# A change to a kernel

A Trainium2 kernel in Tile for eight cores. Each change is traced through the code before it is run; then its result is given, and at the end why.

## The inputs

From the reference program:

~~~python
kernel_name = 'mk_xattn_ffn_d1_seqx_r4_f50d2b'
~~~

The reference program's inputs, by name, type and shape, before any split over the cores:

~~~text
x: bfloat16 [8, 256, 512]
ctx_2048: bfloat16 [8, 256, 512]
mask_Bx1x2048_fk1: bfloat16 [8, 1, 512]
L0_xattn_Wq: bfloat16 [256, 256]
L0_xattn_bq: bfloat16 [256]
L0_xattn_Wk: bfloat16 [256, 256]
L0_xattn_bk: bfloat16 [256]
L0_xattn_Wv: bfloat16 [256, 256]
L0_xattn_bv: bfloat16 [256]
L0_ffn_gate_w: bfloat16 [8, 512]
L0_ffn_w1: bfloat16 [8, 704, 512]
L0_ffn_w2: bfloat16 [8, 512, 352]
~~~

## The kernel

This version passes the check below.

~~~python
from collections import deque
import numpy as np
import ml_dtypes
from concourse import bass, mybir
F32 = mybir.dt.float32
F32R = mybir.dt.float32r
BF = mybir.dt.bfloat16
I32 = mybir.dt.int32
AF = mybir.ActivationFunctionType
ALU = mybir.AluOpType
AX = mybir.AxisListType
NE = 8
CAP = 56
IOFF = (0, 128, 224)
def input_shard_spec():
    ax = ("core_a", "core_b", "hbm")
    return {"x": (ax, None, None), "ctx_2048": (ax, None, None), "mask_Bx1x2048_fk1": (ax, None, None)}
def kernel(tc, ins, outs):
    nc = tc.nc
    V, A, G, T = nc.vector, nc.scalar, nc.gpsimd, nc.tensor
    x, ctx, mask = ins["x"], ins["ctx_2048"], ins["mask_Bx1x2048_fk1"]
    Wq, Wk, Wv = ins["L0_xattn_Wq"], ins["L0_xattn_Wk"], ins["L0_xattn_Wv"]
    bq, bk, bv = ins["L0_xattn_bq"], ins["L0_xattn_bk"], ins["L0_xattn_bv"]
    gw, w1, w2 = ins["L0_ffn_gate_w"], ins["L0_ffn_w1"], ins["L0_ffn_w2"]
    out = outs[0]
    cst = np.zeros((128, 128 + 128 + CAP), np.float32)
    cst[:, 0:128] = np.eye(128)
    cst[:, 128:256] = np.triu(np.ones((128, 128)), 1)
    cst[:, 256:] = np.arange(1, CAP + 1)[None, :]
    cst_d = nc.inline_tensor(cst.astype(ml_dtypes.bfloat16), name="c_bf")
    cf = np.zeros((128, 140), np.float32)
    cf[:, 0:128] = np.eye(128)
    cf[:, 132:140] = np.arange(128)[:, None] // 16 == np.arange(8)[None, :]
    cf[:, 128:132] = (np.arange(128)[:, None] // 16) % 4 == np.arange(4)[None, :]
    cf_d = nc.inline_tensor(cf, name="c_f32")
    with (
        tc.sbuf_pool(name="const", bufs=1) as cp,
        tc.sbuf_pool(name="work", bufs=2) as wp,
        tc.sbuf_pool(name="ffn", bufs=3) as fp,
        tc.psum_pool(name="ps_av", bufs=1) as ps_av,
        tc.psum_pool(name="ps_m", bufs=1) as ps_m,
        tc.psum_pool(name="ps_gu", bufs=2) as ps_gu,
        tc.manual_schedule(engines={mybir.EngineType.PE, mybir.EngineType.Activation, mybir.EngineType.DVE, mybir.EngineType.Pool}),
    ):
        ep_open = tc.sbuf_pool(name="exp", bufs=14)
        ep = ep_open.__enter__()
        sc_open = tc.psum_pool(name="ps_sc", bufs=2)
        ps_sc = sc_open.__enter__()
        ps_l = None
        def ct(shape, dt, name):
            return cp.tile(shape, dt, name=name)
        cs = ct([128, 2, 512], BF, "cs")
        xs = ct([128, 2, 512], BF, "xs")
        nc.sync.dma_start(out=xs[:, 0, :], in_=x[0, 0:128, :])
        nc.scalar.dma_start(out=xs[:, 1, :], in_=x[0, 128:256, :])
        nc.scalar.dma_start(out=cs[:], in_=ctx[0].rearrange("(k p) t -> p k t", p=128))
        wT = {}
        for nm, w in (("k", Wk), ("q", Wq), ("v", Wv)):
            wT[nm] = ct([128, 2, 256], BF, "wT" + nm)
            nc.sync.dma_start_transpose(out=wT[nm][:], in_=w[:, :])
        junk = ct([128, 256], BF, "junk")
        V.memset(junk[:], 0.0)
        gws = ct([8, 512], BF, "gws")
        bb = ct([128, 2, 2], BF, "bb")
        mT = ct([128, 4], BF, "mT")
        cfs = ct([128, 140], F32, "cfs")
        with nc.allow_non_contiguous_dma("tiny"):
            nc.gpsimd.dma_start(out=bb[:, 1, :], in_=bk.rearrange("(k p) -> p k", p=128))
            nc.gpsimd.dma_start(out=bb[:, 0, :], in_=bq.rearrange("(k p) -> p k", p=128))
        nc.gpsimd.dma_start(out=cfs[:], in_=cf_d[:, :])
        with nc.allow_non_contiguous_dma("tiny"):
            nc.gpsimd.dma_start(out=mT[:], in_=mask[0].rearrange("o (k p) -> p (o k)", p=128))
        nc.scalar.dma_start(out=gws[:], in_=gw[:, :])
        ident32, hm, hm8 = cfs[:, 0:128], cfs[:, 128:132], cfs[:, 132:140]
        bvB = ct([128, 256], BF, "bvB")
        nc.gpsimd.dma_start(out=bvB[:], in_=bv.rearrange("(o c) -> o c", o=1).broadcast_to([128, 256]))
        cb = ct([128, 256 + CAP], BF, "cb")
        nc.gpsimd.dma_start(out=cb[:], in_=cst_d[:, :])
        ident, utri, iota1 = cb[:, 0:128], cb[:, 128:256], cb[:, 256 : 256 + CAP]
        ident32r = ct([128, 128], F32R, "ident32r")
        xT = ct([128, 4, 256], BF, "xT")
        nc.sync.dma_start_transpose(out=xT[:], in_=x[0])
        w1f = w1.rearrange("e o h -> (e o) h")
        w2f = w2.rearrange("e h i -> (e h) i")
        w1A = ct([128, 4, 4, 1408], BF, "w1A")
        w1P = [w1A[:, p] for p in range(4)]
        w2A = ct([128, 4, 3, 1024], BF, "w2A")
        w2P = [w2A[:, p] for p in range(4)]
        for p in range(4):
            nc.sync.dma_start_transpose(out=w1P[p], in_=w1f[1408 * p : 1408 * p + 1408, :])
            nc.sync.dma_start_transpose(out=w2P[p][:, 0:2, :], in_=w2f[1024 * p : 1024 * p + 1024, 0:256])
            nc.sync.dma_start_transpose(out=w2P[p][:, 2:3, :], in_=w2f[1024 * p : 1024 * p + 1024, 224:352])
        wps = ps_av.tile([128, 512], F32, name="wps", tag="av")
        for _ in range(18):
            T.matmul(wps[:, 0:256], lhsT=junk[:, 0:128], rhs=junk[:], start=True, stop=True)
        tw = ct([1, 1], F32, "tw")
        V.memset(tw[:], 1.0)
        tw2 = ct([1, 1], F32, "tw2")
        A.activation(out=tw2[:], in_=tw[:], func=AF.Exp)
        mhalf = ct([128, 2], F32, "mhalf")
        V.memset(mhalf[:], -0.5)
        vaug = ct([128, 4, 16, 32], BF, "vaug")
        V.memset(vaug[:, 0:2], 0.0)
        st = ct([128, 2, 6], F32, "st")
        mv = ct([128, 2, 2], F32, "mv")
        for k in range(2):
            V.bn_stats(out=st[:, k, :], in_=xs[:, k, :])
        for k in range(2):
            V.bn_aggr(out=mv[:, k, :], in_=st[:, k, :])
        rs = ct([128, 2], F32, "rs")
        V.tensor_scalar_add(out=rs[:], in0=mv[:, :, 1], scalar1=1e-5)
        G.tensor_tensor(out=rs[:], in0=rs[:], in1=mhalf[:], op=ALU.pow)
        G.memset(vaug[:, 2:4, :, 17:32], 0.0)
        xn = ct([128, 2, 512], BF, "xn")
        for k in range(2):
            V.tensor_scalar(out=xn[:, k, :], in0=xs[:, k, :], scalar1=mv[:, k, 0:1], scalar2=rs[:, k : k + 1],
                            op0=ALU.subtract, op1=ALU.mult)
        bcol = ct([128, 2, 2], F32, "bcol")
        V.tensor_copy(out=bcol[:], in_=bb[:])
        bm0 = ct([128, 1], F32, "bm0")
        V.tensor_tensor(out=bm0[:], in0=bcol[:, 0, 0:1], in1=hm[:, 0:1], op=ALU.mult)
        def pad_rows(p):
            G.memset(w2P[p][0:32, 2, :], 0.0)
        kT = [ct([128, 512], BF, f"kT{b}") for b in range(2)]
        qf = [None, ct([128, 512], BF, "qf")]
        qz = [[ct([128, 512], BF, f"qz{b}_{j}") for j in range(4)] for b in range(2)]
        qps = []
        def project(b, i):
            nm, src = (("q", xn), ("k", cs))[i]
            ps = ps_gu.tile([128, 512], F32, name="proj", tag="gu")
            for k in range(2):
                T.matmul(ps[:], lhsT=wT[nm][:, k, 128 * b : 128 * b + 128], rhs=src[:, k, :], start=(k == 0), stop=(k == 1))
            bc = bcol[:, i, b : b + 1]
            if i:
                if b == 0:
                    A.activation(out=kT[b][:], in_=ps[:], func=AF.Identity, bias=bc)
                else:
                    V.tensor_scalar_add(out=kT[b][:], in0=ps[:], scalar1=bc)
            elif b == 0:
                A.activation(out=qz[b][0][:, 0:256], in_=ps[:, 0:256], func=AF.Identity, bias=bm0[:], scale=hm[:, 0:1])
                V.tensor_scalar(out=qz[b][0][:, 256:], in0=ps[:, 256:], scalar1=bc, scalar2=hm[:, 0:1], op0=ALU.add, op1=ALU.mult)
                qps.append(ps)
            else:
                V.tensor_scalar_add(out=qf[b][:], in0=ps[:], scalar1=bc)
        def split_heads(b, j):
            if b:
                V.tensor_scalar(out=qz[b][j][:], in0=qf[b][:], scalar1=hm[:, j : j + 1], scalar2=None, op0=ALU.mult)
            else:
                V.tensor_scalar(out=qz[b][j][:], in0=qps[0][:], scalar1=bcol[:, 0, 0:1], scalar2=hm[:, j : j + 1], op0=ALU.add, op1=ALU.mult)
        project(0, 1)
        project(0, 0)
        wps2 = ps_m.tile([128, 512], F32, name="wps2", tag="m")
        for _ in range(10):
            T.matmul(wps2[:, 0:256], lhsT=junk[:, 0:128], rhs=junk[:], start=True, stop=True)
        split_heads(0, 1)
        mTf = ct([128, 4], F32, "mTf")
        V.tensor_copy(out=mTf[:], in_=mT[:])
        V.tensor_copy(out=ident32r[:], in_=ident32)
        bvm = ct([128, 4, 256], BF, "bvm")
        def make_v(s):
            ps = (ps_m, ps_gu)[s % 2].tile([128, 512], F32, name="vps", tag=("m", "gu")[s % 2])
            V.tensor_scalar(out=bvm[:, s, :], in0=bvB[:], scalar1=mTf[:, s : s + 1], scalar2=None, op0=ALU.mult)
            G.tensor_copy(out=vaug[:, s, :, 16:17], in_=mT[:, s : s + 1].unsqueeze(1).broadcast_to([128, 16, 1]))
            for k in range(2):
                T.matmul(ps[:, 0:256], lhsT=cs[:, k, 128 * s : 128 * s + 128], rhs=wT["v"][:, k, :], start=(k == 0), stop=(k == 1))
            V.scalar_tensor_tensor(out=vaug[:, s, :, 0:16], in0=ps[:, 0:256].rearrange("p (h d) -> p h d", d=16),
                                   scalar=mTf[:, s : s + 1],
                                   in1=bvm[:, s, :].rearrange("p (h d) -> p h d", d=16), op0=ALU.mult, op1=ALU.add)
        es = {}
        def score(k, pr):
            g, s = divmod(k, 4)
            b, j = g // 2, 2 * (g % 2) + pr
            sc = ps_sc.tile([128, 2, 512], F32, name="sc", tag="sc")
            for i in range(2):
                T.matmul(sc[:, i, :], lhsT=kT[b][64 * i : 64 * i + 64, 128 * s : 128 * s + 128],
                         rhs=qz[b][j][64 * i : 64 * i + 64, :], start=True, stop=True)
            e = ep.tile([128, 2, 512], BF, name="e", tag="e")
            A.activation(out=e[:], in_=sc[:], func=AF.Exp, scale=0.25)
            es[k, pr] = e
        xTr = ct([128, 4, 256], F32R, "xTr")
        at = [ct([128, 4, 128], F32R, f"at{p}") for p in range(2)]
        dens = ct([128, 4, 4, 4], F32, "dens")
        avs = {}
        def attend(k):
            g, s = divmod(k, 4)
            b, u = divmod(g, 2)
            if s == 0:
                avs[g] = ps_av.tile([128, 512], F32, name="av", tag="av")
            av = avs[g]
            for pr in range(2):
                for i in range(2):
                    o = 32 * (2 * i + pr)
                    T.matmul(av[o : o + 32, :], lhsT=vaug[:, s, 8 * b + 2 * u + pr + 4 * i, :], rhs=es[k, pr][:, i, :],
                             start=(s == 0), stop=(s == 3))
            if s == 3:
                ao = wp.tile([128, 512], F32R, name="ao")
                if calm[0]:
                    A.copy(out=ao[:, 0:256], in_=av[:, 0:256])
                    V.tensor_copy(out=ao[:, 256:], in_=av[:, 256:])
                else:
                    V.tensor_copy(out=ao[:], in_=av[:])
                avs[g] = ao
        def turn(g):
            b, u = divmod(g, 2)
            ao = avs[g]
            tp = ps_av.tile([128, 512], F32, name="tp", tag="av")
            for t in range(4):
                T.transpose(tp[:, 128 * t : 128 * t + 128].bitcast(F32R), ao[:, 128 * t : 128 * t + 128], ident32r[:])
            dn = dens[:, g]
            V.tensor_scalar_max(out=dn, in0=tp[:].rearrange("p (t j d) -> p t j d", t=4, j=4)[:, :, :, 16], scalar1=1e-30)
            rd = wp.tile([128, 4, 4], F32, name="rd")
            V.reciprocal(out=rd[:], in_=dn)
            V.tensor_tensor(out=rd[:], in0=rd[:], in1=mTf[:].unsqueeze(2).broadcast_to([128, 4, 4]), op=ALU.mult)
            tv = tp[:].rearrange("p (m r d) -> p m r d", m=8, r=2)[:, :, :, 0:16]
            own = at[b][:].rearrange("p t (i c) -> p (t i) c", i=2)[:, :, 32 * u : 32 * u + 32]
            V.tensor_tensor(out=own.rearrange("p m (r d) -> p m r d", r=2), in0=tv,
                            in1=rd[:].rearrange("p t (i r) -> p (t i) r", i=2).unsqueeze(3).broadcast_to([128, 8, 2, 16]), op=ALU.mult)
        gT = ct([128, 4, 8], F32R, "gT")
        gc = ct([8, 512], F32, "gc")
        def make_gate():
            G.tensor_copy(out=xTr[:], in_=xT[:])
            gst = ct([8, 6], F32, "gst")
            gmv = ct([8, 2], F32, "gmv")
            V.bn_stats(out=gst[:], in_=gws[:])
            V.bn_aggr(out=gmv[:], in_=gst[:])
            V.tensor_scalar(out=gc[:], in0=gws[:], scalar1=gmv[:, 0:1], scalar2=None, op0=ALU.subtract)
        def turn_gate():
            gps = ps_m.tile([128, 512], F32, name="gps", tag="m")
            for k in range(4):
                T.transpose(gps[:, 8 * k : 8 * k + 8], gc[:, 128 * k : 128 * k + 128], ident32[0:8, 0:8])
            V.tensor_copy(out=gT[:], in_=gps[:, 0:32].rearrange("p (k e) -> p k e", k=4))
        lgx = ct([128, 2, 8], F32, "lgx")
        def gate_x(p):
            ps = ps_gu.tile([128, 512], F32, name="lgx", tag="gu")
            for k in range(4):
                T.matmul(ps[:, 0:8], lhsT=xTr[:, k, 128 * p : 128 * p + 128], rhs=gT[:, k, :], start=(k == 0), stop=(k == 3))
            V.tensor_copy(out=lgx[:, p, :], in_=ps[:, 0:8])
        ovf = ct([128, 2, 8], BF, "ovf")
        ones = ct([128, 128], BF, "ones")
        G.memset(ones[:], 1.0)
        bad = ct([1, 16], F32, "bad")
        bads = ct([1, 8, 16], F32, "bads")
        alarm = ct([1, 1], I32, "alarm")
        NC = 80
        group = [list(range(8))]
        told = []
        def check():
            good = ct([128, NC], BF, "good")
            hi = ct([128, 64], BF, "hi")
            dn = dens[:].rearrange("p a b c -> p (a b c)")
            G.tensor_scalar(out=hi[:], in0=dn, scalar1=1e18, scalar2=None, op0=ALU.is_le)
            G.tensor_scalar(out=good[:, 0:64], in0=dn, scalar1=1e-18, scalar2=None, op0=ALU.is_ge)
            G.tensor_tensor(out=good[:, 0:64], in0=good[:, 0:64], in1=hi[:], op=ALU.mult)
            G.tensor_scalar(out=good[:, 64:80], in0=ovf[:].rearrange("p a e -> p (a e)"), scalar1=float(CAP), scalar2=None, op0=ALU.is_le)
            told.append(good)
        def tell():
            good = told.pop()
            tot = ps_av.tile([128, 512], F32, name="tot", tag="av")
            T.matmul(tot[:, 0:NC], lhsT=ones[:], rhs=good[:], start=True, stop=True)
            cnt = ct([1, 1], F32, "cnt")
            V.reduce_sum(out=cnt[:], in_=tot[0:1, 0:NC], axis=AX.X)
            V.tensor_scalar(out=bad[:], in0=cnt[:].broadcast_to([1, 16]), scalar1=128.0 * NC - 0.5, scalar2=None, op0=ALU.is_lt)
            told.append(tc.collective(replica_groups=group, shared_outs=[bads[:]], sems=1))
            cc = told[0].__enter__()
            told.append(cc)
            told.append(cc.remote_dma_broadcast_einops(bads[:], bad[:], remote_sem=cc.sems[0], repeat="R p f -> S p R f"))
        def heard():
            block, cc, inc = told
            cc.wait_inc(cc.sems[0], inc, acquire=[bads[:]])
            block.__exit__(None, None, None)
            V.reduce_max(out=alarm[:], in_=bads[:].rearrange("p r f -> p (r f)"), axis=AX.X)
        def alarm_flag():
            return nc.values_load(alarm[0:1, 0:1], min_val=0, max_val=1)
        every = [[ct([128, 8, 256], BF, f"every{p}{h}") for h in range(2)] for p in range(2)]
        def ship(p, h, zz):
            e = every[p][h]
            with tc.collective(replica_groups=group, shared_outs=[e[:]], sems=1) as cc:
                inc = cc.remote_dma_broadcast_einops(e[:], zz, remote_sem=cc.sems[0], repeat="R p f -> S p R f")
                cc.wait_inc(cc.sems[0], inc, acquire=[e[:]])
            nc.sync.dma_start(out=out[:, 128 * p : 128 * p + 128, 256 * h : 256 * h + 256].rearrange("r p f -> p r f"), in_=e[:])
        def redo(flag):
            ep_open.__exit__(None, None, None)
            rp_open = tc.sbuf_pool(name="redo", bufs=1)
            rp = rp_open.__enter__()
            def rt(shape, dt, name):
                return rp.tile(shape, dt, name=name)
            with tc.If(flag > 0):
                mk = rt([128, 512], F32, "mk")
                off = rt([128, 512], F32, "off")
                mps = ps_l.tile([128, 512], F32, name="mps", tag="l")
                for c in range(4):
                    T.matmul(mps[:, 128 * c : 128 * c + 128], lhsT=mT[:, c : c + 1].broadcast_to([128, 128]), rhs=ident, start=True, stop=True)
                V.tensor_copy(out=mk[:], in_=mps[:])
                V.tensor_scalar(out=off[:], in0=mk[:], scalar1=-1.0, scalar2=1e6, op0=ALU.add, op1=ALU.mult)
                atf = rt([128, 2, 4, 128], F32R, "atf")
                qs = rt([128, 2, 512], BF, "qs")
                ks = rt([128, 2, 512], BF, "ks")
                for b in range(2):
                    V.tensor_copy(out=ks[:, b, :], in_=kT[b][:])
                    V.tensor_copy(out=qs[:, b, :], in_=qz[b][0][:])
                    for j in range(1, 4):
                        V.tensor_tensor(out=qs[:, b, :], in0=qs[:, b, :], in1=qz[b][j][:], op=ALU.add)
                with tc.For_i(0, 2) as b:
                    with tc.For_i(0, 8) as h:
                        qh = rp.tile([128, 512], BF, name="qh")
                        V.tensor_scalar(out=qh[:], in0=qs[:, bass.ds(b, 1), :].rearrange("p o t -> p (o t)"),
                                        scalar1=hm8[:, bass.ds(h, 1)], scalar2=None, op0=ALU.mult)
                        for t in range(4):
                            ss = ps_l.tile([128, 512], F32, name="ss", tag="l")
                            T.matmul(ss[:], lhsT=qh[:, 128 * t : 128 * t + 128], rhs=ks[:, bass.ds(b, 1), :].rearrange("p o t -> p (o t)"),
                                     start=True, stop=True)
                            d = rp.tile([128, 512], F32, name="d")
                            V.scalar_tensor_tensor(out=d[:], in0=ss[:], scalar=0.25, in1=mk[:], op0=ALU.mult, op1=ALU.mult)
                            V.tensor_tensor(out=d[:], in0=d[:], in1=off[:], op=ALU.add)
                            top = rp.tile([128, 1], F32, name="top")
                            V.reduce_max(out=top[:], in_=d[:], axis=AX.X)
                            V.tensor_scalar(out=top[:], in0=top[:], scalar1=-1.0, scalar2=None, op0=ALU.mult)
                            ex = rp.tile([128, 512], BF, name="ex")
                            A.activation(out=ex[:], in_=d[:], func=AF.Exp, bias=top[:])
                            ept = ps_l.tile([128, 512], F32, name="ept", tag="l")[:, :].bitcast(BF)
                            for c in range(4):
                                T.transpose(ept[:, 128 * c : 128 * c + 128], ex[:, 128 * c : 128 * c + 128], ident)
                            exT = rp.tile([128, 4, 128], BF, name="exT")
                            V.tensor_copy(out=exT[:], in_=ept[:, 0:512].rearrange("p (c t) -> p c t", c=4))
                            avf = ps_l.tile([128, 512], F32, name="avf", tag="l")
                            for c in range(4):
                                T.matmul(avf[:, 0:32], lhsT=exT[:, c, :], rhs=vaug[:, c, bass.ds(8 * b + h, 1), :].rearrange("p o d -> p (o d)"),
                                         start=(c == 0), stop=(c == 3))
                            rf = rp.tile([128, 1], F32, name="rf")
                            V.tensor_scalar_max(out=rf[:], in0=avf[:, 16:17], scalar1=1e-30)
                            V.reciprocal(out=rf[:], in_=rf[:])
                            V.tensor_scalar(out=atf[:, bass.ds(b, 1), t, bass.ds(16 * h, 16)].rearrange("p o d -> p (o d)"), in0=avf[:, 0:16],
                                            scalar1=rf[:], scalar2=mTf[:, t : t + 1], op0=ALU.mult, op1=ALU.mult)
                zf = rt([128, 2, 512], F32, "zf")
                cwf = rt([128, 2, 8], F32, "cwf")
                xbT = rt([128, 2, 4, 128], BF, "xbT")
                for p in range(2):
                    lf = ps_l.tile([128, 512], F32, name="lf", tag="l")
                    yf = ps_l.tile([128, 512], F32, name="yf", tag="l")
                    for k in range(4):
                        T.matmul(lf[:, 0:8], lhsT=xTr[:, k, 128 * p : 128 * p + 128], rhs=gT[:, k, :], start=(k == 0), stop=False)
                    for k in range(4):
                        T.matmul(lf[:, 0:8], lhsT=atf[:, p, k, :], rhs=gT[:, k, :], start=False, stop=(k == 3))
                    for k in range(4):
                        T.transpose(yf[:, 128 * k : 128 * k + 128].bitcast(F32R), atf[:, p, k, :], ident32r[:])
                    lgf = rp.tile([128, 8], F32, name="lgf")
                    V.tensor_copy(out=lgf[:], in_=lf[:, 0:8])
                    mf = rp.tile([128, 8], F32, name="mf")
                    V.max(out=mf[:], in_=lgf[:])
                    sf = rp.tile([128, 8], F32, name="sf")
                    V.tensor_scalar(out=sf[:], in0=lgf[:], scalar1=mf[:, 1:2], scalar2=None, op0=ALU.is_ge)
                    V.tensor_tensor(out=zf[:, p, :], in0=yf[:], in1=xs[:, p, :], op=ALU.add)
                    bsf = rp.tile([128, 6], F32, name="bsf")
                    bmf = rp.tile([128, 2], F32, name="bmf")
                    V.bn_stats(out=bsf[:], in_=zf[:, p, :])
                    V.bn_aggr(out=bmf[:], in_=bsf[:])
                    r = rp.tile([128, 1], F32, name="rsf")
                    V.tensor_scalar_add(out=r[:], in0=bmf[:, 1:2], scalar1=1e-5)
                    G.tensor_tensor(out=r[:], in0=r[:], in1=mhalf[:, 0:1], op=ALU.pow)
                    nf = rp.tile([128, 1], F32, name="nf")
                    V.tensor_scalar(out=nf[:], in0=mf[:, 0:1], scalar1=r[:], scalar2=-1.0, op0=ALU.mult, op1=ALU.mult)
                    cf_ = cwf[:, p, :]
                    A.activation(out=cf_, in_=lgf[:], func=AF.Exp, bias=nf[:], scale=r[:])
                    V.tensor_tensor(out=cf_, in0=cf_, in1=sf[:], op=ALU.mult)
                    uf = rp.tile([128, 1], F32, name="uf")
                    V.reduce_sum(out=uf[:], in_=cf_, axis=AX.X)
                    V.reciprocal(out=uf[:], in_=uf[:])
                    V.tensor_scalar(out=cf_, in0=cf_, scalar1=uf[:], scalar2=0.5, op0=ALU.mult, op1=ALU.mult)
                    xf = rp.tile([128, 512], BF, name="xf")
                    V.tensor_scalar(out=xf[:], in0=zf[:, p, :], scalar1=bmf[:, 0:1], scalar2=r[:], op0=ALU.subtract, op1=ALU.mult)
                    xp = ps_l.tile([128, 512], F32, name="xp", tag="l")[:, :].bitcast(BF)
                    for k in range(4):
                        T.transpose(xp[:, 128 * k : 128 * k + 128], xf[:, 128 * k : 128 * k + 128], ident)
                    V.tensor_copy(out=xbT[:, p], in_=xp[:, 0:512].rearrange("p (k t) -> p k t", k=4))
                with tc.For_i(0, 4) as q:
                    with tc.For_i(0, 2) as p:
                        with tc.For_i(0, 2) as ee:
                            gf = [ps_l.tile([128, 512], F32, name=f"gf{h}", tag="l") for h in range(2)]
                            for h in range(2):
                                for k in range(4):
                                    T.matmul(gf[h][:, 0:352], lhsT=xbT[:, bass.ds(p, 1), k, :].rearrange("p o t -> p (o t)"),
                                             rhs=w1A[:, bass.ds(q, 1), k, bass.ds(704 * ee + 352 * h, 352)].rearrange("p o t -> p (o t)"), start=(k == 0), stop=(k == 3))
                            tf = rp.tile([128, 352], F32, name="tf")
                            A.activation(out=tf[:], in_=gf[0][:, 0:352], func=AF.Tanh, scale=0.5)
                            V.scalar_tensor_tensor(out=tf[:], in0=tf[:], scalar=1.0, in1=gf[0][:, 0:352], op0=ALU.add, op1=ALU.mult)
                            af = rp.tile([128, 352], BF, name="af")
                            V.tensor_tensor(out=af[:], in0=tf[:], in1=gf[1][:, 0:352], op=ALU.mult)
                            ap = ps_l.tile([128, 512], F32, name="ap", tag="l")[:, :].bitcast(BF)
                            for i in range(3):
                                T.transpose(ap[:, 128 * i : 128 * i + 128], af[:, IOFF[i] : IOFF[i] + 128], ident)
                            aT = rp.tile([128, 3, 128], BF, name="aT")
                            V.tensor_copy(out=aT[:], in_=ap[:, 0:384].rearrange("p (i t) -> p i t", i=3))
                            yq = ps_l.tile([128, 512], F32, name="yq", tag="l")
                            for i in range(3):
                                T.matmul(yq[:], lhsT=aT[:, i, :], rhs=w2A[:, bass.ds(q, 1), i, bass.ds(512 * ee, 512)].rearrange("p o t -> p (o t)"), start=(i == 0), stop=(i == 2))
                            zs = zf[:, bass.ds(p, 1), :].rearrange("p o t -> p (o t)")
                            V.scalar_tensor_tensor(out=zs, in0=yq[:], scalar=cwf[:, bass.ds(p, 1), bass.ds(ee + 2 * q, 1)].rearrange("p o t -> p (o t)"),
                                                   in1=zs, op0=ALU.mult, op1=ALU.add)
                zb = rt([128, 2, 512], BF, "zb")
                V.tensor_copy(out=zb[:], in_=zf[:])
                for p in range(2):
                    for h in range(2):
                        ship(p, h, zb[:, p, 256 * h : 256 * h + 256])
            rp_open.__exit__(None, None, None)
        later = []
        flag = []
        calm = [False]
        def settle():
            todo = later[:]
            later.clear()
            for f in todo:
                f()
        def ffn(p):
            late = p == 1
            cyc = [0]
            def bank(name):
                if not late:
                    return ps_m.tile([128, 512], F32, name=name, tag="m")[:, :]
                if name not in ("yp", "op", "tps"):
                    return ps_l.tile([128, 512], F32, name=name, tag="l")[:, :]
                cyc[0] += 1
                if cyc[0] % 2:
                    return ps_av.tile([128, 512], F32, name=name, tag="av")[:, :]
                return ps_m.tile([128, 512], F32, name=name, tag="m")[:, :]
            def gu_bank():
                if late:
                    return ps_l.tile([128, 2, 256], F32, name="gu2", tag="l")[:, :, :]
                cyc[0] += 1
                if calm[0] and cyc[0] % 3 == 0:
                    return ps_l.tile([128, 2, 256], F32, name="gu2", tag="l")[:, :, :]
                return ps_gu.tile([128, 2, 256], F32, name="gu", tag="gu")[:, :, :]
            small = bank if late else (lambda name: ps_gu.tile([128, 512], F32, name=name, tag="gu")[:, :])
            yps = bank("yps")
            T.matmul(yps, lhsT=ident, rhs=xs[:, p, :], start=True, stop=False)
            lps = small("lps")
            for k in range(4):
                T.matmul(lps[:, 0:8], lhsT=at[p][:, k, :], rhs=gT[:, k, :], start=(k == 0), stop=(k == 3))
            for k in range(4):
                T.matmul(yps[:, 128 * k : 128 * k + 128], lhsT=at[p][:, k, :], rhs=ident32r[:], start=False, stop=(k == 3))
            lg = wp.tile([128, 8], F32, name="lg")
            V.tensor_tensor(out=lg[:], in0=lps[:, 0:8], in1=lgx[:, p, :], op=ALU.add)
            mx = wp.tile([128, 8], F32, name="mx")
            V.max(out=mx[:], in_=lg[:])
            sel = wp.tile([128, 8], BF, name="sel")
            V.tensor_scalar(out=sel[:], in0=lg[:], scalar1=mx[:, 1:2], scalar2=None, op0=ALU.is_ge)
            bst = wp.tile([128, 6], F32, name="bst")
            bmv = wp.tile([128, 2], F32, name="bmv")
            V.bn_stats(out=bst[:], in_=yps)
            V.bn_aggr(out=bmv[:], in_=bst[:])
            r = wp.tile([128, 1], F32, name="r")
            V.tensor_scalar_add(out=r[:], in0=bmv[:, 1:2], scalar1=1e-5)
            G.tensor_tensor(out=r[:], in0=r[:], in1=mhalf[:, 0:1], op=ALU.pow)
            y1 = wp.tile([128, 512], F32, name="y1")
            (A.copy if late else V.tensor_copy)(out=y1[:], in_=yps)
            yield 0.7, 0.9
            cps = small("cum")
            T.matmul(cps[:, 0:8], lhsT=utri, rhs=sel[:], start=True, stop=True)
            posm = ovf[:, p, :]
            V.scalar_tensor_tensor(out=posm, in0=cps[:, 0:8], scalar=1.0, in1=sel[:], op0=ALU.add, op1=ALU.mult)
            P = wp.tile([128, 8, CAP], BF, name="P")
            def place(a, b):
                V.tensor_tensor(out=P[:, a:b, :], in0=iota1.unsqueeze(1).broadcast_to([128, b - a, CAP]),
                                in1=posm[:, a:b].unsqueeze(2).broadcast_to([128, b - a, CAP]), op=ALU.is_equal)
            place(0, 2)
            xb = wp.tile([128, 512], BF, name="xb")
            if late:
                nb = wp.tile([128, 1], F32, name="nb")
                V.tensor_scalar(out=nb[:], in0=bmv[:, 0:1], scalar1=r[:], scalar2=-1.0, op0=ALU.mult, op1=ALU.mult)
                A.activation(out=xb[:], in_=y1[:], func=AF.Identity, bias=nb[:], scale=r[:])
            else:
                V.tensor_scalar(out=xb[:], in0=y1[:], scalar1=bmv[:, 0:1], scalar2=r[:], op0=ALU.subtract, op1=ALU.mult)
            place(2, 8)
            nm = wp.tile([128, 1], F32, name="nm")
            V.tensor_scalar(out=nm[:], in0=mx[:, 0:1], scalar1=r[:], scalar2=-1.0, op0=ALU.mult, op1=ALU.mult)
            yield 0.1, 1.7
            xds = {}
            def dispatch(q):
                dps = bank("dps") if late or calm[0] or q != 1 else small("dps")
                for k in range(4):
                    T.matmul(dps[:, 2 * CAP * k : 2 * CAP * (k + 1)], lhsT=xb[:, 128 * k : 128 * k + 128],
                             rhs=P[:, 2 * q : 2 * q + 2, :].rearrange("p e c -> p (e c)"), start=True, stop=True)
                xd = fp.tile([128, 4, 2 * CAP], BF, name=f"xd{p}", bufs=4)
                src = dps[:, 0 : 8 * CAP].rearrange("p (k c) -> p k c", k=4)
                if calm[0]:
                    A.activation(out=xd[:], in_=src, func=AF.Copy)
                else:
                    V.tensor_copy(out=xd[:], in_=src)
                xds[q] = xd
            acs = {}
            def up(e):
                w, xd, c0 = w1P[e // 2], xds[e // 2], CAP * (e % 2)
                gu = gu_bank()
                th = fp.tile([128, 3 * CAP], F32, name=f"th{p}")
                def evac():
                    A.activation(out=th[:], in_=gu[:, 0, 0 : 3 * CAP], func=AF.Tanh, scale=0.5)
                    a1 = fp.tile([128, 3 * CAP], F32, name=f"a1{p}")
                    V.scalar_tensor_tensor(out=a1[:], in0=th[:], scalar=1.0, in1=gu[:, 0, 0 : 3 * CAP], op0=ALU.add, op1=ALU.mult)
                    ac = fp.tile([128, 3 * CAP], BF, name=f"ac{p}", bufs=5)
                    V.tensor_tensor(out=ac[:], in0=a1[:], in1=gu[:, 1, 0 : 3 * CAP], op=ALU.mult)
                    acs[e] = ac
                for half in range(2):
                    for i in range(3):
                        o = 704 * (e % 2) + 352 * half + IOFF[i]
                        for k in range(4):
                            T.matmul(gu[:, half, CAP * i : CAP * i + CAP], lhsT=w[:, k, o : o + 128], rhs=xd[:, k, c0 : c0 + CAP],
                                     start=(k == 0), stop=(k == 3))
                        if i == 2 and half:
                            later.append(evac)
                        yield 0.13, 0.0
            ysb = wp.tile([128, 4, 512], BF, name="ysb")
            def down(q):
                yp = bank("yp")
                for i in range(3):
                    for ee in range(2):
                        m = 64 if i < 2 else CAP
                        T.matmul(yp[64 * ee : 64 * ee + m, :], lhsT=acs[2 * q + ee][:, CAP * i : CAP * i + m],
                                 rhs=w2P[q][:, i, 512 * ee : 512 * ee + 512], start=(i == 0), stop=(i == 2))
                if late and q == 3:
                    A.activation(out=ysb[:, q, 0:256], in_=yp[:, 0:256], func=AF.Copy)
                    V.tensor_copy(out=ysb[:, q, 256:512], in_=yp[:, 256:512])
                elif calm[0]:
                    A.activation(out=ysb[:, q, :], in_=yp, func=AF.Copy)
                else:
                    V.tensor_copy(out=ysb[:, q, :], in_=yp)
            def weights():
                pe = wp.tile([128, 8], F32, name="pe")
                A.activation(out=pe[:], in_=lg[:], func=AF.Exp, bias=nm[:], scale=r[:])
                V.tensor_tensor(out=pe[:], in0=pe[:], in1=sel[:], op=ALU.mult)
                sm = wp.tile([128, 1], F32, name="sm")
                V.reduce_sum(out=sm[:], in_=pe[:], axis=AX.X)
                V.reciprocal(out=sm[:], in_=sm[:])
                cw = wp.tile([128, 8], BF, name="cw")
                V.tensor_scalar(out=cw[:], in0=pe[:], scalar1=sm[:], scalar2=0.5, op0=ALU.mult, op1=ALU.mult)
                G.memset(Pw[:, :, CAP:64], 0.0)
                G.tensor_tensor(out=Pw[:, :, 0:CAP], in0=P[:], in1=cw[:].unsqueeze(2).broadcast_to([128, 8, CAP]), op=ALU.mult)
            Pw = wp.tile([128, 8, 64], BF, name="Pw")
            Pc = wp.tile([128, 4, 128], BF, name="Pc")
            dispatch(0)
            yield 0.27, 0.0
            dispatch(1)
            yield 0.27, 0.7
            for q in range(4):
                if not late:
                    pad_rows(q)
                yield from up(2 * q)
                if q >= 2:
                    settle()
                    down(q - 2)
                    yield 0.9, 0.0
                yield from up(2 * q + 1)
                if q + 2 < 4:
                    dispatch(q + 2)
                    yield 0.27, 0.0
                if q == 0:
                    later.append(weights)
                if q == 2:
                    tpb = bank("tps").bitcast(BF)
                    for qq in range(4):
                        T.transpose(tpb[:, 128 * qq : 128 * qq + 128], Pw[:, 2 * qq : 2 * qq + 2, :].rearrange("p e c -> p (e c)"), ident)
                    (A.copy if calm[0] else V.tensor_copy)(out=Pc[:], in_=tpb[:, 0:512].rearrange("p (q c) -> p q c", q=4))
                    yield 0.3, 0.0
            settle()
            down(2)
            yield 0.9, 0.4
            z = wp.tile([128, 2, 256], BF, name="z")
            parts = 2 if late else 1
            w = 512 // parts
            ops = [bank("op") if not late else ps_l.tile([128, 512], F32, name="op", tag="l")[:, :] for _ in range(parts)]
            def combine(h, qs):
                for q in qs:
                    T.matmul(ops[h][:, 0:w], lhsT=Pc[:, q, :], rhs=ysb[:, q, w * h : w * h + w], start=(q == 0), stop=(q == 3))
            if late:
                for h in range(parts):
                    combine(h, (0, 1))
            settle()
            down(3)
            yield 0.9, 0.8
            for h in range(parts):
                combine(h, (2, 3) if late else range(4))
                V.tensor_tensor(out=z[:].rearrange("p a b -> p (a b)")[:, w * h : w * h + w], in0=ops[h][:, 0:w],
                                in1=y1[:, w * h : w * h + w], op=ALU.add)
            ev = every[p]
            if p == 0:
                heard()
            else:
                flag.append(alarm_flag())
            with tc.collective(replica_groups=group, shared_outs=[e[:] for e in ev], sems=2) as cc:
                incs = [cc.remote_dma_broadcast_einops(ev[h][:], z[:, h, :], remote_sem=cc.sems[h], repeat="R p f -> S p R f")
                        for h in range(2)]
                for h in range(2):
                    cc.wait_inc(cc.sems[h], incs[h], acquire=[ev[h][:]])
                    nc.sync.dma_start(out=out[:, 128 * p : 128 * p + 128, 256 * h : 256 * h + 256].rearrange("r p f -> p r f"), in_=ev[h][:])
        urgent = deque()
        fillers = deque()
        for s in range(4):
            fillers.append((s, 0.45, lambda s=s: make_v(s)))
        fillers.append((5, 0.5, lambda: project(1, 1)))
        fillers.append((6, 0.5, lambda: project(1, 0)))
        fillers.append((8, 0.0, make_gate))
        fillers.append((11, 0.3, turn_gate))
        fillers.append((13, 0.5, lambda: gate_x(0)))
        fillers.append((14, 0.5, lambda: gate_x(1)))
        splits = {5: (0, 2), 6: (0, 3), 9: (1, 0), 10: (1, 1), 11: (1, 2), 12: (1, 3)}
        for k in range(0, 16, 2):
            n = 2 * k + 5
            if k < 14:
                urgent.append((n, 0.7, lambda k=k: (attend(k), attend(k + 1))))
            else:
                urgent.append((31, 0.4, lambda: attend(14)))
                urgent.append((33, 0.4, lambda: attend(15)))
            if k % 4 == 2:
                urgent.append((n + 2, 0.3, lambda k=k: turn(k // 4)))
        genA = ffn(0)
        alive = True
        ready, chain = 21, 2
        def step(gen):
            nonlocal alive
            try:
                return next(gen)
            except StopIteration:
                alive = False
                return 0.0, 0.0
        for n in range(32):
            settle()
            score(n // 2, n % 2)
            if n in splits:
                split_heads(*splits[n])
            budget = 0.45 if n < 24 else 0.62
            if chain and alive and n >= ready:
                c, l = step(genA)
                budget -= c
                ready = n + max(1, int(l / 0.9 + 0.99))
                chain -= 1
            while urgent and urgent[0][0] <= n:
                _, c, f = urgent.popleft()
                f()
                budget -= c
            while fillers and fillers[0][0] <= n and budget > 0.1:
                _, c, f = fillers.popleft()
                f()
                budget -= c
            while alive and budget > 0.06 and n >= ready:
                c, l = step(genA)
                budget -= c
                if l:
                    ready = n + max(1, int(l / 0.9 + 0.99))
        calm[0] = True
        sc_open.__exit__(None, None, None)
        l_open = tc.psum_pool(name="ps_l", bufs=4)
        ps_l = l_open.__enter__()
        clock, ready_a = 0.0, 0.0
        gen_b, ready_b, chain_b = ffn(1), 0.0, True
        waits = 0
        checked = None
        while alive or gen_b is not None or urgent:
            settle()
            if checked is not None and clock > checked + 1.5:
                tell()
                checked = None
            if urgent and waits <= 0:
                _, c, f = urgent.popleft()
                f()
                clock += c
                waits, ready_b = (1.0, clock + 1.8) if not urgent else (0.9, 0.0)
                waits_end = clock + waits
                continue
            if urgent and clock >= waits_end:
                waits = 0
                continue
            b_ok = not urgent and gen_b is not None and ready_b <= clock
            a_ok = alive and ready_a <= clock
            if b_ok and (chain_b or not a_ok):
                try:
                    c, l = next(gen_b)
                    clock += c
                    ready_b = clock + l
                    if l == 0.7:
                        chain_b = False
                        check()
                        checked = clock
                except StopIteration:
                    gen_b = None
            elif a_ok:
                c, l = step(genA)
                clock += c
                ready_a = clock + l
            else:
                clock += 0.1
        redo(flag[0])
        l_open.__exit__(None, None, None)
~~~

## The check

Each version is built for the chip and then run in the instruction-level simulator with its race detector on. The run must end, and the outputs must be finite and agree with the reference within bounds. A version can fail by a data race, a semaphore race, a deadlock, NaN or inf, wrong values, a read of memory that it has not written, or a refusal by the build. The simulator fills memory that was never written with NaN and refuses most reads of bytes that still belong to an earlier tile. Tile gives a tile its slot at its first write; tiles of one tag take their slots in the order in which the code first writes them, while other ready work may be reordered; a deadlock over slots is found when the kernel is built.

## Change 1, to the kernel above

~~~diff
--- before.py
+++ after.py
@@ -508,20 +508,18 @@
                             later.append(evac)
                         yield 0.13, 0.0
             ysb = wp.tile([128, 4, 512], BF, name="ysb")
-            def down(q):
-                yp = bank("yp")
+            def down(q, h0=0, h1=2, name="yp"):
+                a, b = 256 * h0, 256 * h1
+                yp = bank(name)
                 for i in range(3):
                     for ee in range(2):
                         m = 64 if i < 2 else CAP
-                        T.matmul(yp[64 * ee : 64 * ee + m, :], lhsT=acs[2 * q + ee][:, CAP * i : CAP * i + m],
-                                 rhs=w2P[q][:, i, 512 * ee : 512 * ee + 512], start=(i == 0), stop=(i == 2))
-                if late and q == 3:
-                    A.activation(out=ysb[:, q, 0:256], in_=yp[:, 0:256], func=AF.Copy)
-                    V.tensor_copy(out=ysb[:, q, 256:512], in_=yp[:, 256:512])
-                elif calm[0]:
-                    A.activation(out=ysb[:, q, :], in_=yp, func=AF.Copy)
+                        T.matmul(yp[64 * ee : 64 * ee + m, a:b], lhsT=acs[2 * q + ee][:, CAP * i : CAP * i + m],
+                                 rhs=w2P[q][:, i, 512 * ee + a : 512 * ee + b], start=(i == 0), stop=(i == 2))
+                if calm[0]:
+                    A.activation(out=ysb[:, q, a:b], in_=yp[:, a:b], func=AF.Copy)
                 else:
-                    V.tensor_copy(out=ysb[:, q, :], in_=yp)
+                    V.tensor_copy(out=ysb[:, q, a:b], in_=yp[:, a:b])
             def weights():
                 pe = wp.tile([128, 8], F32, name="pe")
                 A.activation(out=pe[:], in_=lg[:], func=AF.Exp, bias=nm[:], scale=r[:])
@@ -545,8 +543,8 @@
                 yield from up(2 * q)
                 if q >= 2:
                     settle()
-                    down(q - 2)
-                    yield 0.9, 0.0
+                    down(q - 2, 0, 1 if late else 2)
+                    yield 0.45 if late else 0.9, 0.0
                 yield from up(2 * q + 1)
                 if q + 2 < 4:
                     dispatch(q + 2)
@@ -560,36 +558,49 @@
                     (A.copy if calm[0] else V.tensor_copy)(out=Pc[:], in_=tpb[:, 0:512].rearrange("p (q c) -> p q c", q=4))
                     yield 0.3, 0.0
             settle()
-            down(2)
-            yield 0.9, 0.4
-            z = wp.tile([128, 2, 256], BF, name="z")
-            parts = 2 if late else 1
-            w = 512 // parts
-            ops = [bank("op") if not late else ps_l.tile([128, 512], F32, name="op", tag="l")[:, :] for _ in range(parts)]
-            def combine(h, qs):
+            down(2, 0, 1 if late else 2)
+            yield 0.45 if late else 0.9, 0.4
+            z = wp.tile([128, 512], BF, name="z")
+            ev = every[p]
+            def combine(op, a, b, qs):
                 for q in qs:
-                    T.matmul(ops[h][:, 0:w], lhsT=Pc[:, q, :], rhs=ysb[:, q, w * h : w * h + w], start=(q == 0), stop=(q == 3))
-            if late:
-                for h in range(parts):
-                    combine(h, (0, 1))
+                    T.matmul(op[:, 0 : b - a], lhsT=Pc[:, q, :], rhs=ysb[:, q, a:b], start=(q == 0), stop=(q == 3))
+            def finish(op, a, b):
+                V.tensor_tensor(out=z[:, a:b], in0=op[:, 0 : b - a], in1=y1[:, a:b], op=ALU.add)
+            def send(cc, h):
+                return cc.remote_dma_broadcast_einops(ev[h][:], z[:, 256 * h : 256 * h + 256], remote_sem=cc.sems[h], repeat="R p f -> S p R f")
+            def store(cc, h, inc):
+                cc.wait_inc(cc.sems[h], inc, acquire=[ev[h][:]])
+                nc.sync.dma_start(out=out[:, 128 * p : 128 * p + 128, 256 * h : 256 * h + 256].rearrange("r p f -> p r f"), in_=ev[h][:])
             settle()
-            down(3)
-            yield 0.9, 0.8
-            for h in range(parts):
-                combine(h, (2, 3) if late else range(4))
-                V.tensor_tensor(out=z[:].rearrange("p a b -> p (a b)")[:, w * h : w * h + w], in0=ops[h][:, 0:w],
-                                in1=y1[:, w * h : w * h + w], op=ALU.add)
-            ev = every[p]
-            if p == 0:
+            if not late:
+                down(3)
+                yield 0.9, 0.8
+                op = bank("op")
+                combine(op, 0, 512, range(4))
+                finish(op, 0, 512)
                 heard()
+                with tc.collective(replica_groups=group, shared_outs=[e[:] for e in ev], sems=2) as cc:
+                    incs = [send(cc, h) for h in range(2)]
+                    for h in range(2):
+                        store(cc, h, incs[h])
             else:
-                flag.append(alarm_flag())
-            with tc.collective(replica_groups=group, shared_outs=[e[:] for e in ev], sems=2) as cc:
-                incs = [cc.remote_dma_broadcast_einops(ev[h][:], z[:, h, :], remote_sem=cc.sems[h], repeat="R p f -> S p R f")
-                        for h in range(2)]
-                for h in range(2):
-                    cc.wait_inc(cc.sems[h], incs[h], acquire=[ev[h][:]])
-                    nc.sync.dma_start(out=out[:, 128 * p : 128 * p + 128, 256 * h : 256 * h + 256].rearrange("r p f -> p r f"), in_=ev[h][:])
+                with tc.collective(replica_groups=group, shared_outs=[e[:] for e in ev], sems=2) as cc:
+                    down(3, 0, 1)
+                    op = [ps_l.tile([128, 512], F32, name="op", tag="l")[:, :] for _ in range(2)]
+                    combine(op[0], 0, 256, (0, 1))
+                    down(0, 1, 2)
+                    combine(op[0], 0, 256, (2, 3))
+                    finish(op[0], 0, 256)
+                    incs = [send(cc, 0)]
+                    for q in range(1, 4):
+                        down(q, 1, 2)
+                    combine(op[1], 256, 512, range(4))
+                    finish(op[1], 256, 512)
+                    incs.append(send(cc, 1))
+                    flag.append(alarm_flag())
+                    for h in range(2):
+                        store(cc, h, incs[h])
         urgent = deque()
         fillers = deque()
         for s in range(4):
~~~

### Trace

1. The hunks in order.
 - `down(q, h0, h1, name)`: now takes a column range. It writes `yp[..., a:b]` in PSUM (tag `av` or `m` when late), reads `acs[2q]`, `acs[2q+1]` (pool `ffn`, tag `ac{p}`) and `w2P[q]`, and writes `ysb[:, q, a:b]`. The split evacuation for `late and q == 3` is gone.
 - Loop call: `down(q - 2, 0, 1 if late else 2)`, with a smaller cost yielded for the late pass.
 - Tail: `down(2, 0, 1 if late else 2)`; `z` becomes `[128, 512]`; `combine`, `finish`, `send`, `store` replace inline code.
 - Early branch (`p == 0`): `down(3)`, one `op` bank, `heard()`, then the collective.
 - Late branch: `down(3, 0, 1)`, two `op` tiles of tag `l`, the second halves `down(0..3, 1, 2)`, and both sends, all inside the collective, with `alarm_flag()` after the second send.

2. Shapes of `down`. For h0=0, h1=1: a=0, b=256. The output is `yp[64*ee : 64*ee+m, 0:256]`, with m = 64, 64, 56, and rhs is `w2P[q][:, i, 512*ee : 512*ee+256]`, 256 columns. For h0=1: `yp[.., 256:512]` and `512*ee+256 : 512*ee+512`. Both match. lhsT `CAP*i : CAP*i+64` for i=1 is 56:120 of 168; for i=2 it is 112:168. Rows 56..63 first take finite columns of the neighbouring block, as before. The output is 1 KiB of fp32 in one bank, and SBUF stays inside its rows.

3. Could the `start` flag of ee=1 wipe the group of ee=0 in one bank? The Trainium skill's PSUM page says `first_mm` clears the bank over the 32-partition quadrants written. ee=0 writes partitions 0..63, ee=1 writes 64..127, so the quadrants are disjoint. i=2 with m=56 stays in the same quadrants and leaves rows 56..63 at their two-step sum. `Pw[:, :, CAP:64]` is memset to 0, so those rows are multiplied by zero. Nothing changes here.

4. Are all bytes of late `ysb` written before `combine`? `combine(op[0], 0, 256, (0, 1))` reads `ysb[:, 0:2, 0:256]`, written by first halves of `down(0)` and `down(1)`. `(2, 3)` reads q=2 and q=3, columns 0:256, written by `down(2, 0, 1)` and `down(3, 0, 1)`. `combine(op[1], 256, 512, range(4))` follows the second halves of q = 0, 1, 2, 3. Every reader has an earlier writer in code order.

5. What do the second halves keep alive? `down(0, 1, 2)` near the end reads `acs[0]` and `acs[1]` again; later `down(1,1,2)` reads `acs[2]`, `acs[3]`; `down(2,1,2)` reads `acs[4]`, `acs[5]`; `down(3,1,2)` reads `acs[6]`, `acs[7]`. The tiles come from `ac = fp.tile([128, 3 * CAP], BF, name=f"ac{p}", bufs=5)`. That line is outside the diff: five slots, eight tiles.

6. The slots in the passing code, late pass. q=0 and q=1 queue evacs 0..3. At q=2, `up(4)`, then `settle()` makes `acs[4]` the fifth at the latest, then the whole `down(0)` reads `acs[0]`, `acs[1]` for the last time. `up(5)` ends by appending its evac, so `acs[5]` is written after `down(0)` and takes a freed slot. `down(1)` frees two more before `acs[7]`. Five slots suffice exactly.

7. The same run after the change. `acs[0]`..`acs[4]` fill slots 0..4. `down(0, 0, 1)` is no longer the last reader of `acs[0]`. Evac 5 then runs at a `settle()` before the q=3 `down(1, 0, 1)`, with `V.tensor_tensor(out=ac[:], ...)` as the first write of a sixth tile. It needs one of `acs[0]`..`acs[4]` released, and a release depends on all accessors of the tile. Their last readers are PE matmuls of `down(0,1,2)`, `down(1,1,2)` and `down(2,1,2)`, all in the late branch after `down(3, 0, 1)`.

8. Can those readers run earlier? `tc.manual_schedule` names PE, Activation, DVE and Pool, so their instructions keep code order. On PE, `down(2, 0, 1)` precedes `down(0, 1, 2)` and reads `acs[5]`; `down(3, 0, 1)` reads `acs[6]` and `acs[7]`. So evac 5 on DVE waits for PE to finish `down(0, 1, 2)`, which sits behind `down(2, 0, 1)`, which waits for evac 5's data. The cycle is closed whatever the timing.

 Could the early pass's tiles lend a slot? The name is `ac0` there and `ac1` here, so the tags differ; were the tag shared, there would be fewer free slots, not more.

9. Remaining places. Early pass: `h0=0, h1=2` gives whole downs, so `ac0` keeps its last readers as before. `op` late: tag `l`, four slots; op[0] is written at its first combine and op[1] after op[0]'s combines. Earlier `gu2` tiles are all evacuated by the `settle()` before, so that order has no cycle of its own. `z[:, 256*h : 256*h+256]` is [128, 256], as the old `z[:, h, :]` was. How the builder treats compute inside an open collective is not printed; the verdict does not depend on it.

10. Weighing. Operand shapes, PSUM regions and data coverage are consistent. The one fault is the lifetime of `ac1`: five slots, with all five holders needing readers placed after the sixth tile's consumer. It is certain on every schedule and met when slots are assigned at build. The forecast is a deadlock.

Verdict before the run: it deadlocks (chance of passing: 3 in 100).

### Result

The version deadlocked.

~~~text
concourse.bass_interp.DeadlockException: Deadlock detected!
Tile ac1_1273 (needed by I-1274, InstTensorTensor from kernel.py::499) is waiting for a slot of tag 'ac1' (without tag= or offset=, a tile's tag is its name) of pool 'ffn' (bufs=5); all of that tag's slots are held by ac1_1070, ac1_1117, ac1_1165, ac1_1196, ac1_1234.
If the tiles on a line above must be live at the same time, raise bufs= for their tag or give some of them another tag.
Core 0, ins I-1309, InstTensorScalarPtr from kernel.py::497 deadlocked waiting for instruction I-1274, InstTensorTensor from kernel.py::499 to start in instruction I-1309
Core 0, ins I-1311, InstTensorTensor from kernel.py::499 deadlocked waiting for instruction I-1309, InstTensorScalarPtr from kernel.py::497 to complete in instruction I-1311
Core 0, ins I-1311, InstTensorTensor from kernel.py::499 deadlocked waiting for instruction I-1274, InstTensorTensor from kernel.py::499 to start in instruction I-1311
Core 0, ins I-1348, InstTensorScalarPtr from kernel.py::497 deadlocked waiting for instruction I-1309, InstTensorScalarPtr from kernel.py::497 to start in instruction I-1348
Core 0, ins I-1348, InstTensorScalarPtr from kernel.py::497 deadlocked waiting for instruction I-1311, InstTensorTensor from kernel.py::499 to start in instruction I-1348
Core 0, ins I-1350, InstTensorTensor from kernel.py::499 deadlocked waiting for instruction I-1348, InstTensorScalarPtr from kernel.py::497 to complete in instruction I-1350
Core 0, ins I-1350, InstTensorTensor from kernel.py::499 deadlocked waiting for instruction I-1311, InstTensorTensor from kernel.py::499 to start in instruction I-1350
Core 0, ins I-1353, InstMatmult from kernel.py::517 deadlocked waiting for instruction I-1274, InstTensorTensor from kernel.py::499 to complete in instruction I-1353
Core 0, ins I-1354, InstMatmult from kernel.py::517 deadlocked waiting for instruction I-1353, InstMatmult from kernel.py::517 to start in instruction I-1354
[cut]
~~~

## Trying a fix

Step 7 already found this fault: `ac1_1273`, first written by I-1274, is its sixth tile, and the five holders `ac1_1070` to `ac1_1234` are `acs[0]` to `acs[4]`. All eight late tiles must be live until the second halves, so tag `ac1` needs eight slots.

~~~diff
--- before.py
+++ after.py
@@ -496,5 +496,5 @@
                     a1 = fp.tile([128, 3 * CAP], F32, name=f"a1{p}")
                     V.scalar_tensor_tensor(out=a1[:], in0=th[:], scalar=1.0, in1=gu[:, 0, 0 : 3 * CAP], op0=ALU.add, op1=ALU.mult)
-                    ac = fp.tile([128, 3 * CAP], BF, name=f"ac{p}", bufs=5)
+                    ac = fp.tile([128, 3 * CAP], BF, name=f"ac{p}", bufs=8 if late else 5)
                     V.tensor_tensor(out=ac[:], in0=a1[:], in1=gu[:, 1, 0 : 3 * CAP], op=ALU.mult)
                     acs[e] = ac
~~~

With eight slots no late evacuation waits for a reader placed behind it. Three more tiles of 336 bytes cost about 1 KiB per partition; a recount of the pools gives roughly 205 KB of the usable 213 KB, and the redo pool also fits. The `yp` and `op` tiles are evacuated in code order. The remaining risk is the compute and `alarm_flag()` inside the open late collective, which the deadlock may have hidden. Chance of passing: 85 in 100.

The patched version passed the check.

The passing run confirms that eight slots close the deadlock, and that the check accepts the compute and `alarm_flag()` inside the late collective; the patched version was not run on a chip. It does not measure the SBUF total, which the forecast only estimates. The patch cures the fault and adds no order. It gives up three more slots of 336 bytes per partition, and no part of the change. The early pass needs no mending, since its downs stay whole.

## Why change 1 failed

A tile of a full tag gets a slot only when an earlier one is released, and a release waits for every reader. The message shows the first half: all five slots of `ac1` are held while I-1274 waits. The second half is how Tile releases a tile. Before the change, `down(q - 2)` read both column halves at once, so `down(0)` freed two slots before the sixth tile's first write. After it, the last readers of all five holders stand on PE behind `down(2, 0, 1)`, which reads the sixth tile; the message shows a matmul waiting for I-1274, and the printed code gives the order of the later readers, which the cut message does not list. With `bufs=8 if late else 5` no late `ac1` tile waits for a release.

On a chip. The build stops while the instructions are being ordered, so no program exists and nothing reaches a chip.

The trace in hindsight. The forecast of a deadlock was right. Steps 5 to 8 decided it, and they hold: step 7 names the readers that keep the slots, and step 8 shows that they stand behind the consumer of the sixth tile. Step 8 rests on `tc.manual_schedule` keeping code order, which the message's start-after-start waits on DVE and PE support. Step 9 left open how compute inside an open collective is treated; the patched version keeps those lines and passes, so the check accepts them.

To carry over. When a change splits a consumer and moves part of it later, recount for each tile it reads how many of that tag are live before the new last reader, against `bufs`, and see whether the freeing reader stands behind an instruction needing the next tile.
